# Forming the LoRA-up difference operand in the vector engine's split routine of a Strassen-style adaptive FFN kernel

A Trainium2 kernel in raw Bass, reviewed for correctness before it was run.

## The reference

~~~python
import numpy as np
import jax
import jax.numpy as jnp
def _softmax(x, axis=-1):
    return jax.nn.softmax(x, axis=axis)
def _gelu(x):
    return jax.nn.gelu(x, approximate=True)
def _silu(x):
    return jax.nn.silu(x)
def _sigmoid(x):
    return jax.nn.sigmoid(x)
def _layernorm(x, axis=-1, eps=1e-05):
    m = jnp.mean(x, axis=axis, keepdims=True)
    v = jnp.var(x, axis=axis, keepdims=True)
    return (x - m) / jnp.sqrt(v + eps)
def _scatter_add(tgt, idx, src, axis=0):
    return tgt.at[idx].add(src)
def _segment_sum(src, seg, n):
    return jax.ops.segment_sum(src, seg, n)
kernel_name = 'mk_adaln_ffn_d1_seqx_r4_dd4f9b'
def setup_inputs(seed: int=0):
    np.random.seed(seed)
    _w = jnp.asarray
    def _rec_inputs():
        import jax
        import jax.numpy as jnp
        _rk = jax.random.key(seed)
        x = -0.000125 + 0.9999 * jax.random.normal(jax.random.fold_in(_rk, 1), (8, 256, 1024), jnp.float32)
        _lenS = 256 - jax.random.randint(jax.random.fold_in(_rk, 7), (8,), 0, max(1, 256 // 4) + 1, jnp.int32)
        _lenS2 = 256 - jax.random.randint(jax.random.fold_in(_rk, 8), (8,), 0, max(1, 256 // 4) + 1, jnp.int32)
        itok_B_3_7 = jax.random.randint(jax.random.fold_in(_rk, 11), (8,), 3, 8, jnp.int32)
        return (x, itok_B_3_7)
    x, itok_B_3_7 = _rec_inputs()
    def _L0_cond_setup():
        import jax, jax.numpy as jnp
        import numpy as np
        MAX_LORAS, OUT, IN = (8, 1024, 1024)
        B, S = (4, 512)
        key = jax.random.key(seed)
        k1, k2, k3 = jax.random.split(key, 3)
        x = jax.random.normal(k1, (B, S, IN), dtype=jnp.float32)
        weight = jax.random.normal(k2, (MAX_LORAS, OUT, IN), dtype=jnp.float32) * 0.02
        adapter_ids = jax.random.randint(k3, (B,), 0, MAX_LORAS, dtype=jnp.int32)
        return {'x': x, 'weight': weight, 'adapter_ids': adapter_ids}
    _L0_cond_all = _L0_cond_setup()
    _L0_cond_in = {k: v for k, v in _L0_cond_all.items() if k in ('weight',)}
    del _L0_cond_all
    def _L0_ffn_setup():
        import jax, jax.numpy as jnp
        import numpy as np
        D_IN = 1024
        D_OUT = 1024
        RANK = 16
        NUM_EXPERTS = 8
        TOP_K = 2
        SCALING = 32.0 / RANK
        key = jax.random.key(seed)
        ks = jax.random.split(key, 6)
        x = jax.random.normal(ks[0], (4, 512, D_IN), dtype=jnp.float32)
        W_base = jax.random.normal(ks[1], (D_OUT, D_IN), dtype=jnp.float32) * (1.0 / np.sqrt(D_IN))
        b_base = jax.random.normal(ks[2], (D_OUT,), dtype=jnp.float32) * 0.01
        W_router = jax.random.normal(ks[3], (NUM_EXPERTS, D_IN), dtype=jnp.float32) * 0.01
        A_stack = jax.random.uniform(ks[4], (NUM_EXPERTS, RANK, D_IN), dtype=jnp.float32, minval=-1.0, maxval=1.0) * (1.0 / np.sqrt(D_IN))
        B_stack = jax.random.normal(ks[5], (NUM_EXPERTS, D_OUT, RANK), dtype=jnp.float32) * 0.02
        return {'x': x, 'W_base': W_base, 'b_base': b_base, 'W_router': W_router, 'A_stack': A_stack, 'B_stack': B_stack}
    _L0_ffn_all = _L0_ffn_setup()
    _L0_ffn_in = {k: v for k, v in _L0_ffn_all.items() if k in ('W_base', 'b_base', 'W_router', 'A_stack', 'B_stack')}
    del _L0_ffn_all
    return {'x': x, 'itok_B_3_7': itok_B_3_7, 'L0_cond_weight': _L0_cond_in['weight'], 'L0_ffn_W_base': _L0_ffn_in['W_base'], 'L0_ffn_b_base': _L0_ffn_in['b_base'], 'L0_ffn_W_router': _L0_ffn_in['W_router'], 'L0_ffn_A_stack': _L0_ffn_in['A_stack'], 'L0_ffn_B_stack': _L0_ffn_in['B_stack']}
def reference(x, itok_B_3_7, L0_cond_weight, L0_ffn_W_base, L0_ffn_b_base, L0_ffn_W_router, L0_ffn_A_stack, L0_ffn_B_stack):
    import jax
    import jax.numpy as jnp
    def _L0_cond_ref(x, weight, adapter_ids):
        import jax, jax.numpy as jnp
        import numpy as np
        MAX_LORAS, OUT, IN = (8, 1024, 1024)
        B, S = (4, 512)
        w = weight[adapter_ids]
        return jnp.einsum('bsi,boi->bso', x, w)
    def _L0_ffn_ref(x, W_base, b_base, W_router, A_stack, B_stack):
        import jax, jax.numpy as jnp
        import numpy as np
        D_IN = 1024
        D_OUT = 1024
        RANK = 16
        NUM_EXPERTS = 8
        TOP_K = 2
        SCALING = 32.0 / RANK
        orig_shape = x.shape
        xf = x.reshape(-1, D_IN)
        logits = xf @ W_router.T
        probs = jax.nn.softmax(logits, axis=-1)
        topk_p, topk_i = jax.lax.top_k(probs, TOP_K)
        topk_p = topk_p / jnp.sum(topk_p, axis=-1, keepdims=True)
        combine = jnp.sum(jax.nn.one_hot(topk_i, NUM_EXPERTS, dtype=xf.dtype) * topk_p[..., None], axis=1)
        h = jnp.einsum('nd,erd->ner', xf, A_stack)
        h = h * combine[..., None]
        lora_out = jnp.einsum('ner,eor->no', h, B_stack) * SCALING
        base_out = xf @ W_base.T + b_base
        out = base_out + lora_out
        return out.reshape(orig_shape[:-1] + (D_OUT,))
    x = x + _L0_ffn_ref(_L0_cond_ref(x, L0_cond_weight, itok_B_3_7), L0_ffn_W_base, L0_ffn_b_base, L0_ffn_W_router, L0_ffn_A_stack, L0_ffn_B_stack)
    return x
_drawn_inputs = setup_inputs
def setup_inputs(seed=0):
    import zlib
    import numpy as np
    out = dict(_drawn_inputs(seed))
    spreads = {}
    factors = {'L0_ffn_b_base': 6.611}
    for name, (base, spread) in spreads.items():
        noise = np.random.default_rng([zlib.crc32(name.encode()), seed]).standard_normal(out[name].shape)
        drawn = base * np.exp(spread * noise) if base else spread * noise
        out[name] = jnp.asarray(drawn.astype(out[name].dtype))
    for name, factor in factors.items():
        out[name] = (out[name] * factor).astype(out[name].dtype)
    return out
~~~

## The kernel before

This version passed the check below.

Parts that the change does not touch are left out, as marked.

~~~python
from contextlib import ExitStack
import concourse.bass as bass
import numpy as np
from concourse import mybir
from concourse.alu_op_type import AluOpType as ALU
F32 = mybir.dt.float32
F32R = mybir.dt.float32r
ACT = mybir.ActivationFunctionType
AX = mybir.AxisListType
P = 128
SEQS, TOK, D = 8, 256, 1024
KT = D // P
HT = KT // 2
EXPERTS, RANK = 8, 16
SCALING = 32.0 / RANK
PAIRS = SEQS // 2
PTOK = 2 * TOK
NQ = PTOK // P
GROUPS = 2
GSEQS = SEQS // GROUPS
SLOT = D
RAW = 6
WSLOTS = 4
OUTS = 12
HI, LO = 0, 1
CG = 4
NR = P // CG
C_EXP, C_TRI, C_QUARTER = 0, P, P + EXPERTS * EXPERTS
C_ALL = C_QUARTER + CG
P1, P2, P5, P6, P7, P4, P3 = range(7)
PRODUCTS = 7
R0, R1, R2 = 0, 2, 4
S_FROM = {P1: R0, P2: R1, P5: R1, P6: R1, P7: R0, P4: R2, P3: R1}
QUARTERS = [("A11", R0, (0, 0)), ("A12", R1, (0, 1)), ("A21", R2, (1, 0)), ("A22", R1, (1, 1)),
            ("A22b", R2, (1, 1)), ("A12b", R0, (0, 1))]
STARTS = 4
START = [("x", 0, 0), ("x", 0, 1), ("w", 0, 0), ("w", 0, 1), ("w", 0, 2), ("w", 0, 3)]
X0, X1, W0, W1 = range(STARTS)
ACT_MOVES = [(X0, 0, 4), (X1, 0, 4)]
SP_MOVES = [(W0, 0, 4), (W0, 4, 8), (W1, 0, 4), (W1, 4, 8)]
HI_PIECES = [(X0, 0, 2), (X0, 2, 4), (X1, 0, 2), (X1, 2, 4), (W0, 0, 2), (W0, 2, 4), (W0, 4, 8), (W1, 0, 4),
             (W1, 4, 8)]
LO_PIECES = [(X0, 0, 2), (X0, 2, 4), (X1, 0, 2), (X1, 2, 4), (W0, 0, 4), (W0, 4, 8), (W1, 0, 4), (W1, 4, 8)]
START_STEPS = [(0, 0, 8), (1, 0, 4), (1, 4, 8)]
WARM, WARM_N = 26, 2 * P
END = [(0, TOK), (TOK, PTOK)]
RESIDENT = {(0, 5): [("a", 0, 0)], (2, 5): [("b", 0, 0)]}
# ... lines 48 to 59 left out
def step_splits(s, t):
    items = step_ring(s, t)
    if (s, t) == (2, 6):
        items = items + [("bd", 0, 0)]
    if s % GSEQS == GSEQS - 1 and t >= 4:
        items = items + [("T" if t < 6 else "S", s // GSEQS, (P1, t % 2))]
# ... lines 66 to 94 left out
SPLIT = {key: n + 1 for n, key in enumerate(split_order())}
def sum_order():
    order = [("bd", 0, 0)]
    for g in range(GROUPS):
        for kind, j in (("T", P5), ("S", P5), ("T", P6), ("S", P6), ("T", P7), ("S", P7), ("T", P4), ("S", P3)):
            order += [(kind, g, (j, 0)), (kind, g, (j, 1))]
    return order
SUM = {key: n + 1 for n, key in enumerate(sum_order())}
# ... lines 103 to 118 left out
LOADS = load_order()
LANDED = {}
for _n, (_key, _slot) in enumerate(LOADS):
    LANDED[_key] = (_slot, 16 * sum(q == _slot for _, q in LOADS[:_n + 1]))
def piece_count(pieces, i, k):
    return next(n + 1 for n, (j, a, b) in enumerate(pieces) if j == i and a <= k < b)
def tile_steps(i):
    return KT if START[i][0] == "w" else HT
PASSES = [("t1", m) for m in range(HT)] + [("C11", m) for m in range(HT)] + [("t2", m) for m in range(HT)] + \
# ... lines 128 to 133 left out
OUT_SLOT = {"t1": 0, "C11": 0, "t2": 4, "C12": 4, "t3": 8, "C22": 8, "C21": 0}
OUT_HALF = {"t1": (0, 0), "C11": (0, 0), "t2": (0, 1), "C12": (0, 1), "t3": (1, 1), "C22": (1, 1), "C21": (1, 0)}
def build(nc, x, ids, w_cond, w_base, w_router, lora_a, lora_b, bias, consts, out):
    with ExitStack() as ctx:
        def sb(name, shape, dt=F32):
            return ctx.enter_context(nc.sbuf_tensor(name, shape, dt))
        def psum(name):
            return ctx.enter_context(nc.psum_tensor(name, [P, 512], F32))
        def sem(name):
            return ctx.enter_context(nc.semaphore(name))
        raw = sb("raw", [P, RAW, SLOT])
        x_hl = sb("x_hl", [P, 2, KT, 2, TOK], F32R)
        wc_hl = sb("wc_hl", [P, WSLOTS, 2, KT, P], F32R)
# ... lines 147 to 214 left out
        GATE_STEPS = 17
# ... lines 216 to 242 left out
        def split_src(key):
# ... lines 244 to 248 left out
            else:
                slot = LANDED[("b", 0, 0) if kind == "bd" else key][0]
            v = raw[:, slot].rearrange("p (k n) -> p k n", n=TOK if kind == "x" else P)
            return v[:, 0:HT] if kind == "bd" else v
        def piece(v, i, a, b):
            n = v.shape[1] // tile_steps(i)
# ... lines 255 to 257 left out
        def move_piece(issuer, i, a, b, src):
            issuer.dma_start(piece(raw[:, i], i, a, b), piece(src, i, a, b)).then_inc(piece_in(i, b), 16)
        def moved(i, k):
            return piece_in(i, next(b for j, a, b in ACT_MOVES + SP_MOVES if j == i and a <= k < b))
        @block.sync
        def _(sp):
# ... lines 264 to 276 left out
            def wait_free(key):
# ... lines 278 to 288 left out
                else:
                    sp.wait_ge(lo_done, SPLIT[("bd", 0, 0) if kind == "b" else key])
            in_slot = {}
            for i, a, b in SP_MOVES:
                move_piece(nc.sync, i, a, b, source(START[i]))
            for n, (key, slot) in enumerate(LOADS):
                if n >= STARTS:
                    if slot in in_slot:
                        wait_free(in_slot[slot])
                    nc.sync.dma_start(raw[:, slot], source(key)).then_inc(raw_in[slot], 16)
                in_slot[slot] = key
            g = GROUPS - 1
# ... lines 301 to 353 left out
        def _(act):
            def hi(key):
# ... lines 356 to 358 left out
                elif kind == "S":
                    name = {P1: "A11", P2: "A12", P4: "A22b"}[j[0]]
                    slot, landed = LANDED[name, i, j[1]]
                    act.wait_ge(raw_in[slot], landed)
                elif kind != "T":
                    slot, landed = LANDED[key]
                    act.wait_ge(raw_in[slot], landed)
                if kind == "S" and j[0] >= P5:
                    act.wait_ge(product_done, made(i, j[0] - 2, 2 * j[1] + 1))
                if kind == "T" and j[0] in (P6, P7, P4):
                    act.wait_ge(product_done, made(i, {P6: P1, P7: P2, P4: P5}[j[0]], HT - 1))
                if kind == "x" and i and i % GSEQS == 0:
                    act.wait_ge(product_done, made(i // GSEQS - 1, P6, HT - 1))
                if kind == "x" and i > GSEQS and i % GSEQS == 1:
                    act.wait_ge(product_done, made(i // GSEQS - 1, P7, HT - 1))
                if kind == "w" and i and i % GSEQS == 0 and j < 4:
                    act.wait_ge(product_done, made(i // GSEQS - 1, P4 if j < 2 else P3, 2 * (j % 2) + 1))
                nc.scalar.copy(split_dst(key, HI), split_src(key)).then_inc(hi_done, 1)
            def h_high(p):
                act.wait_ge(h_gated, p + 1)
                nc.scalar.copy(h_hl[:, p % 2, HI], h_sb[:]).then_inc(h_hi, 1)
            def exp_and_h(p):
                act.wait_ge(gate_step, p * GATE_STEPS + 3)
                nc.scalar.activation(expd[:], shifted[:], ACT.Exp).then_inc(exp_done, 1)
                act.wait_ge(h_done, p + 1)
                if p:
                    act.wait_ge(h_split, p)
                nc.scalar.copy(h_sb[:], ps_h[:]).then_inc(h_copied, 1)
            for i, a, b in ACT_MOVES:
                move_piece(nc.scalar, i, a, b, x[START[i][1], START[i][2]])
            for i, a, b in HI_PIECES:
                act.wait_ge(moved(i, b - 1), 16)
                nc.scalar.copy(piece(split_dst(START[i], HI), i, a, b), piece(split_src(START[i]), i, a, b)) \
                    .then_inc(start_hi, 1)
            for key in START[STARTS:]:
                hi(key)
            for g in range(GROUPS):
                stages = base_splits(g)
                for s in range(GSEQS * g, GSEQS * (g + 1)):
                    for t in range(KT):
                        c = s * KT + t + 1
                        if (s, t) == (0, 6):
                            act.wait_ge(consts_in, 16)
                            nc.scalar.copy(expand[:], const_sb[:, C_EXP:C_EXP + P]).then_inc(expand_in, 1)
                        act.wait_ge(cond_done, c)
                        nc.scalar.copy(xc_low[:, t % 2], bank_x[t % HT][:, TOK:]).then_inc(low_copied, 1)
                        if t < KT - 2:
                            for key in step_splits(s, t):
                                hi(key)
                        act.wait_ge(xc_summed, c)
                        nc.scalar.copy(xc_hl[:, t, HI, s % 2 * TOK:(s % 2 + 1) * TOK],
                                       xp[:, s // 2 % 2, t, s % 2 * TOK:(s % 2 + 1) * TOK]).then_inc(xc_hi, 1)
                        for key in late_splits(s, t):
                            hi(key)
                        if s % GSEQS == 2 and t == 2:
                            h_high(2 * g)
                    if s % GSEQS == 1:
                        exp_and_h(2 * g)
                for key in stages["window"][:2]:
                    hi(key)
                for key in stages["window"][2:]:
                    hi(key)
                exp_and_h(2 * g + 1)
                for key in stages[P1]:
                    hi(key)
                h_high(2 * g + 1)
                for j in (P2, P5, P6, P7, P4, P3):
                    for key in stages[j]:
                        hi(key)
        @block.vector
        def _(dve):
            nc.vector.memset(gate_rows[:, 0:WARM_N].bitcast(F32), 0.0).then_inc(warm_clear, 1)
            def lo(key):
                dve.wait_ge(hi_done, SPLIT[key])
                nc.vector.tensor_tensor(split_dst(key, LO), split_src(key), split_dst(key, HI).bitcast(F32),
                                        ALU.subtract).then_inc(lo_done, 1)
            def total(dst, a, b, op):
                nc.vector.tensor_tensor(dst, a, b, op).then_inc(summed, 1)
            def t_sum(j):
                for h in range(2):
                    x11, x21 = half(xp[:, 0, 0:HT], h), half(xp[:, 0, HT:KT], h)
                    x12, x22 = half(xp[:, 1, 0:HT], h), half(xp[:, 1, HT:KT], h)
                    if j == P5:
                        total(x11, x12, x11, ALU.subtract)
                    elif j == P6:
                        total(x11, x22, x11, ALU.subtract)
                    elif j == P7:
                        total(x12, x22, x12, ALU.subtract)
                    else:
                        total(x11, x21, x11, ALU.subtract)
            def s_sum(g, j):
                for h in range(2):
                    r0, r1, r2 = raw[:, R0 + h], raw[:, R1 + h], raw[:, R2 + h]
                    if j == P5:
                        for name in ("A21", "A22"):
                            slot, landed = LANDED[name, g, h]
                            dve.wait_ge(raw_in[slot], landed)
                        total(r1, r2, r1, ALU.add)
                    elif j == P6:
                        total(r1, r1, r0, ALU.subtract)
                    elif j == P7:
                        total(r0, r0, r2, ALU.subtract)
                    else:
                        slot, landed = LANDED["A12b", g, h]
                        dve.wait_ge(raw_in[slot], landed)
                        total(r1, r0, r1, ALU.subtract)
            def first_pass(g, c, m):
                o = OUT_SLOT[c] + m
                j = {"t1": P1, "t2": P6, "t3": P7, "C21": P4}[c]
                i = HT * OUT_HALF[c][0] + m
                dve.wait_ge(product_done, made(g, j, m))
                dve.wait_ge(res_in[o], 16 * (2 * g + (2 if c == "C21" else 1) if o < HT else g + 1))
                nc.vector.scalar_tensor_tensor(out_sb[:, o], bank_x[m][:], bias_sb[:, i:i + 1], out_sb[:, o],
                                               ALU.add, ALU.add).then_inc(pass_done, 1)
            def last_pass(g, c, m):
                o = OUT_SLOT[c] + m
                dve.wait_ge(product_done, made(g, {"C11": P2, "C22": P7, "C12": P3}[c], m))
                dve.wait_ge(pass_done, passed(g, {"C11": "t1", "C22": "t3", "C12": "t2"}[c], m))
                nc.vector.tensor_tensor(out_sb[:, o], bank_y[m][:], out_sb[:, o], ALU.add).then_inc(pass_done, 1)
            def end_passes(g):
                o = OUT_SLOT["C12"] + HT - 1
                dve.wait_ge(end_clear, 1)
                for n, (a, b) in enumerate(END):
                    dve.wait_ge(end_done, n + 1)
                    nc.vector.tensor_tensor(out_sb[:, o, a:b], bank_x[n][:, 0:b - a], out_sb[:, o, a:b], ALU.add) \
                        .then_inc(end_pass, 1)
            def gate_h(p):
                dve.wait_ge(gate_t_done, p + 1)
                dve.wait_ge(h_copied, p + 1)
                nc.vector.tensor_tensor(h_sb[:], h_sb[:], ps_tok[:], ALU.mult).then_inc(h_gated, 1)
            def h_low(p):
                dve.wait_ge(h_hi, p + 1)
                nc.vector.tensor_tensor(h_hl[:, p % 2, LO], h_sb[:], h_hl[:, p % 2, HI].bitcast(F32), ALU.subtract) \
                    .then_inc(h_split, 1)
            def make_gate(p):
                mx, denom, inv, two, inv2 = (stat[:, i] for i in range(5))
                at = [0]
                def chain(ins):
                    at[0] += 1
                    ins.then_inc(gate_step, 1)
                def ready():
                    dve.wait_ge(gate_step, p * GATE_STEPS + at[0])
                def per_token(s):
                    return s[:, :, None].broadcast_to([P, NQ, EXPERTS])
                v4 = [P, NQ, EXPERTS, EXPERTS]
                dve.wait_ge(router_done, p + 1)
                chain(nc.vector.transpose(logit_sb[:].rearrange("p q n -> p (q n)"), ps_logit[:, 0:P]))
                ready()
                chain(nc.vector.tensor_reduce(mx, logit, AX.X, ALU.max))
                ready()
                chain(nc.vector.tensor_tensor(shifted[:], logit, per_token(mx), ALU.subtract))
                dve.wait_ge(exp_done, p + 1)
                chain(nc.vector.tensor_reduce(denom, expd[:], AX.X, ALU.add))
                ready()
                chain(nc.vector.reciprocal(inv, denom))
                ready()
                chain(nc.vector.tensor_tensor(probs[:], expd[:], per_token(inv), ALU.mult))
                ready()
                of_j = probs[:, :, None, :].broadcast_to(v4)
                of_e = probs[:, :, :, None].broadcast_to(v4)
                nc.vector.tensor_tensor(above, of_j, of_e, ALU.is_gt)
                chain(nc.vector.tensor_tensor(equal, of_j, of_e, ALU.is_equal))
                ready()
                if p == 0:
                    dve.wait_ge(consts_in, 16)
                for_q = before[:, None].broadcast_to(v4)
                chain(nc.vector.tensor_tensor(equal, equal, for_q, ALU.mult))
                ready()
                chain(nc.vector.tensor_tensor(above, above, equal, ALU.add))
                ready()
                chain(nc.vector.tensor_reduce(rank[:], above, AX.X, ALU.add))
                ready()
                chain(nc.vector.scalar_tensor_tensor(gate[:], rank[:], 2.0, probs[:], ALU.is_lt, ALU.mult))
                ready()
                chain(nc.vector.tensor_reduce(two, gate[:], AX.X, ALU.add))
                ready()
                chain(nc.vector.reciprocal(inv2, two))
                ready()
                chain(nc.vector.scalar_tensor_tensor(gate[:], gate[:], SCALING, per_token(inv2), ALU.mult, ALU.mult))
                ready()
                if p == 0:
                    dve.wait_ge(gate_clear, 1)
                chain(nc.vector.tensor_copy(gate_hl[:, :, 0:EXPERTS], gate[:]))
                ready()
                chain(nc.vector.tensor_tensor(gate_hl[:, :, EXPERTS:2 * EXPERTS], gate[:],
                                              gate_hl[:, :, 0:EXPERTS].bitcast(F32), ALU.subtract))
                ready()
                chain(nc.vector.transpose(gate_cols, gate_hl[:].bitcast(F32).rearrange("p q n -> p (q n)")))
                ready()
                nc.vector.tensor_tensor(gate_rows[:].rearrange("p (j n) -> p j n", j=CG),
                                        gate_cols[:, None].broadcast_to([P, CG, P]),
                                        quarter[:, :, None].broadcast_to([P, CG, P]), ALU.mult).then_inc(gate_ready, 1)
                assert at[0] == GATE_STEPS
            for i, a, b in LO_PIECES:
                dve.wait_ge(start_hi, piece_count(HI_PIECES, i, b - 1))
                nc.vector.tensor_tensor(piece(split_dst(START[i], LO), i, a, b), piece(split_src(START[i]), i, a, b),
                                        piece(split_dst(START[i], HI), i, a, b).bitcast(F32), ALU.subtract) \
                    .then_inc(start_lo, 1)
            for key in START[STARTS:]:
                lo(key)
            def split(keys):
                for key in keys:
                    if key[0] == "bd":
                        b_raw = raw[:, LANDED["b", 0, 0][0]]
                        n = HT * P
                        total(b_raw[:, 0:n], b_raw[:, 0:n], b_raw[:, n:], ALU.subtract)
                    lo(key)
            for g in range(GROUPS):
                stages = base_splits(g)
                for s in range(GSEQS * g, GSEQS * (g + 1)):
                    for t in range(KT):
                        c = s * KT + t + 1
                        xc = xp[:, s // 2 % 2, t, s % 2 * TOK:(s % 2 + 1) * TOK]
                        dve.wait_ge(low_copied, c)
                        nc.vector.tensor_tensor(xc, bank_x[t % HT][:, 0:TOK], xc_low[:, t % 2], ALU.add) \
                            .then_inc(xc_summed, 1)
                        if t < KT - 2:
                            split(step_splits(s, t))
                        dve.wait_ge(xc_hi, c)
                        nc.vector.tensor_tensor(xc_hl[:, t, LO, s % 2 * TOK:(s % 2 + 1) * TOK], xc,
                                                xc_hl[:, t, HI, s % 2 * TOK:(s % 2 + 1) * TOK].bitcast(F32),
                                                ALU.subtract).then_inc(xc_lo, 1)
                        split(late_splits(s, t))
                        if s % GSEQS == 2 and t == 2:
                            gate_h(2 * g)
                        if s % GSEQS == 2 and t == 3:
                            h_low(2 * g)
                    if s % GSEQS == 1:
                        make_gate(2 * g)
                if g == 0:
                    dve.wait_ge(bias_in, 16)
                for key in stages["window"]:
                    lo(key)
                make_gate(2 * g + 1)
                t_sum(P5)
                for key in stages[P1]:
                    lo(key)
                first_pass(g, "t1", 0)
                s_sum(g, P5)
                first_pass(g, "t1", 1)
                first_pass(g, "t1", 2)
                gate_h(2 * g + 1)
                first_pass(g, "t1", 3)
                for key in stages[P2][:2]:
                    lo(key)
                h_low(2 * g + 1)
                last_pass(g, "C11", 0)
                last_pass(g, "C11", 1)
                t_sum(P6)
                last_pass(g, "C11", 2)
                for key in stages[P2][2:]:
                    lo(key)
                s_sum(g, P6)
                last_pass(g, "C11", 3)
                for key in stages[P5][:2]:
                    lo(key)
                t_sum(P7)
                for key in stages[P5][2:]:
                    lo(key)
                s_sum(g, P7)
                for key in stages[P6][:2]:
                    lo(key)
                first_pass(g, "t2", 0)
                t_sum(P4)
                first_pass(g, "t2", 1)
                for key in stages[P6][2:]:
                    lo(key)
                first_pass(g, "t2", 2)
                first_pass(g, "t2", 3)
                for key in stages[P7]:
                    lo(key)
                first_pass(g, "t3", 0)
                last_pass(g, "C22", 0)
                s_sum(g, P3)
                for m in (1, 2):
                    first_pass(g, "t3", m)
                    last_pass(g, "C22", m)
                for key in stages[P4][:1]:
                    lo(key)
                first_pass(g, "t3", 3)
                last_pass(g, "C22", 3)
                for key in stages[P4][1:2]:
                    lo(key)
                first_pass(g, "C21", 0)
                for key in stages[P4][2:]:
                    lo(key)
                first_pass(g, "C21", 1)
                first_pass(g, "C21", 2)
                first_pass(g, "C21", 3)
                last = g == GROUPS - 1
                if last:
                    o = OUT_SLOT["C12"] + HT - 1
                    dve.wait_ge(pass_done, passed(g, "t2", HT - 1))
                    nc.vector.tensor_tensor(out_sb[:, o], bank_y[HT - 1][:], out_sb[:, o], ALU.add).then_inc(end_clear, 1)
                for key in stages[P3][:2]:
                    lo(key)
                last_pass(g, "C12", 0)
                last_pass(g, "C12", 1)
                for key in stages[P3][2:3]:
                    lo(key)
                last_pass(g, "C12", 2)
                if last:
                    end_passes(g)
                else:
                    last_pass(g, "C12", 3)
                for key in stages[P3][3:]:
                    lo(key)
        @block.tensor
        def _(pe):
            def product(ps, w_hi, w_lo, v_hi, v_lo, start, stop, resumed=False):
                nc.tensor.matmul(ps, w_hi, v_hi, start=start, stop=False, skip_group_check=resumed)
                nc.tensor.matmul(ps, w_hi, v_lo, start=False, stop=False, skip_group_check=resumed)
                return nc.tensor.matmul(ps, w_lo, v_hi, start=False, stop=stop, skip_group_check=resumed)
            def cond_bank(s, t):
                c = s * KT + t
                if s % GSEQS == 0 and t < HT:
                    if s:
                        pe.wait_ge(pass_done, passed(s // GSEQS - 1, "C21", t))
                else:
                    pe.wait_ge(xc_summed, c - HT + 1)
                return bank_x[t % HT]
            def wide(ps, s, t, k, stop=False):
                return nc.tensor.matmul(ps[:], wc_hl[:, slot_of(s, t), HI, k], x_hl[:, s % 2, k].rearrange("p h n -> p (h n)"),
                                        start=(k == 0), stop=stop)
            def narrow(ps, s, t, k, stop=False):
                return nc.tensor.matmul(ps[:, TOK:], wc_hl[:, slot_of(s, t), LO, k], x_hl[:, s % 2, k, HI],
                                        start=False, stop=stop)
            def first_cond():
                for t, a, b in START_STEPS:
                    w, ps = (W0, W1)[t], bank_x[t]
                    for k in range(a, b):
                        pe.wait_ge(start_hi, piece_count(HI_PIECES, w, k))
                        pe.wait_ge(start_lo, piece_count(LO_PIECES, X0 if k < HT else X1, k % HT))
                        wide(ps, 0, t, k)
                    for k in range(a, b):
                        pe.wait_ge(start_lo, piece_count(LO_PIECES, w, k))
                        mm = narrow(ps, 0, t, k, stop=(k == KT - 1))
                    if b == KT:
                        mm.then_inc(cond_done, 1)
            def cond(s, t):
                u = t + 1
                pe.wait_ge(hi_done, SPLIT["w", s, t])
                if t == 0:
                    pe.wait_ge(lo_done, SPLIT["x", s, 0])
                    pe.wait_ge(lo_done, SPLIT["x", s, 1])
                ps = cond_bank(s, t)
                for k in range(KT):
                    wide(ps, s, t, k)
                pe.wait_ge(hi_done, SPLIT["w", s, u])
                ps_u = cond_bank(s, u)
                wide(ps_u, s, u, 0)
                pe.wait_ge(lo_done, SPLIT["w", s, t])
                for k in range(KT):
                    mm = narrow(ps, s, t, k, stop=(k == KT - 1))
                mm.then_inc(cond_done, 1)
                pe.wait_ge(lo_done, SPLIT["w", s, u])
                for k in range(KT):
                    narrow(ps_u, s, u, k)
                for k in range(1, KT):
                    mm = wide(ps_u, s, u, k, stop=(k == KT - 1))
                mm.then_inc(cond_done, 1)
            def router(p):
                if p == 0:
                    pe.wait_ge(wr_in, 16)
                if p == 2:
                    pe.wait_ge(pass_done, passed(0, "C12", HT - 1))
                for k in range(KT):
                    if k == 0 or k >= KT - 2:
                        pe.wait_ge(xc_summed, p * (2 * KT) + KT + (KT - 2 if k == 0 else k + 1))
                    for j in range(CG):
                        mm = nc.tensor.matmul(ps_logit[j * NR:(j + 1) * NR, 0:P], wr_sb[:, k],
                                              xp[:, p % 2, k, j * P:(j + 1) * P],
                                              start=(k == 0), stop=(k == KT - 1), tile_position=(0, j * NR))
                mm.then_inc(router_done, 1)
            def lora_down(p):
                if p == 0:
                    pe.wait_ge(lo_done, SPLIT["a", 0, 0])
                for k in range(KT):
                    if k == 0 or k >= KT - 2:
                        pe.wait_ge(xc_lo, p * (2 * KT) + KT + (KT - 2 if k == 0 else k + 1))
                    mm = product(ps_h[:], a_hl[:, HI, k], a_hl[:, LO, k], xc_hl[:, k, HI], xc_hl[:, k, LO],
                                 k == 0, k == KT - 1)
                mm.then_inc(h_done, 1)
            def gate_to_rows(p):
                if p == 0:
                    pe.wait_ge(expand_in, 1)
                pe.wait_ge(gate_ready, p + 1)
                nc.tensor.matmul(ps_tok[:], expand[:], gate_rows[:], start=True, stop=True).then_inc(gate_t_done, 1)
            def lora_up(ps, i, n):
                return product(ps, b_hl[:, HI, i], b_hl[:, LO, i], h_hl[:, n, HI], h_hl[:, n, LO], False, True,
                               resumed=True)
            def wait_bank(g, j, m):
                if j == P2 and m == 0:
                    pe.wait_ge(gate_ready, 2 * g + 2)
                elif j == P2 and m == 1:
                    pe.wait_ge(h_copied, 2 * g + 2)
                elif j == P2 and m == 3:
                    pe.wait_ge(h_gated, 2 * g + 2)
                elif j in (P5, P6, P7, P4, P3):
                    pe.wait_ge(pass_done, passed(g, {P5: "C11", P6: "t1", P7: "t2", P4: "t3", P3: "C22"}[j], m))
            def end_tile(g):
                w, v = pair_of(g, P3) + 1, t_buffer(P3)
                for n, (a, b) in enumerate(END):
                    pe.wait_ge(pass_done, passed(g, "C21", n))
                    ps = bank_x[n][:, 0:b - a]
                    for k in range(HT):
                        i = HT + k
# ... lines 766 to 770 left out
            def second(g, j):
# ... lines 772 to 774 left out
                for m in range(HT):
# ... lines 776 to 788 left out
                    if j == P2:
                        if m == 0:
                            pe.wait_ge(lo_done, SPLIT["bd", 0, 0])
                        mm = lora_up(bank_y[m][:], m, 0)
                    if j == P7:
# ... lines 794 to 820 left out
def kernel(x, itok_B_3_7, L0_cond_weight, L0_ffn_W_base, L0_ffn_b_base, L0_ffn_W_router, L0_ffn_A_stack,
# ... lines 822 to 853 left out
    args = [nc.dram_tensor(n, a.shape, mybir.dt.from_np(a.dtype), kind="ExternalInput").ap()
            for n, a in arrays.items()]
    out = nc.dram_tensor("out", (PAIRS, KT, P, PTOK), F32, kind="ExternalOutput").ap()
# ... lines 857 to 860 left out
~~~

## The change

The kernel needs the stacked LoRA-up matrix both as it is ("b") and as the difference of its two halves ("bd"), each split into a high and a low float32r part. The change forms the difference in place in the raw slot as soon as the low part of "b" has been taken, one step before "bd" is split. The scalar engine then finds `summed` already raised when it reaches "bd", and need not wait for the vector engine to come round to the subtraction.

~~~diff
--- before.py
+++ after.py
@@ -557,13 +557,13 @@
             for key in START[STARTS:]:
                 lo(key)
             def split(keys):
                 for key in keys:
-                    if key[0] == "bd":
-                        b_raw = raw[:, LANDED["b", 0, 0][0]]
+                    lo(key)
+                    if key[0] == "b":
+                        b_raw = raw[:, LANDED[key][0]]
                         n = HT * P
                         total(b_raw[:, 0:n], b_raw[:, 0:n], b_raw[:, n:], ALU.subtract)
-                    lo(key)
             for g in range(GROUPS):
                 stages = base_splits(g)
                 for s in range(GSEQS * g, GSEQS * (g + 1)):
                     for t in range(KT):
~~~

## The check

The check is the build for the chip, then a run in the instruction-level simulator with its race detector on. The run must end, and the outputs must be finite and agree with the reference within bounds. The ways it can end:

A. it passes
B. a data race: two accesses to the same memory (SBUF, PSUM or DRAM) that nothing orders, a PSUM bank conflict among them
C. a semaphore race: a wait that different increments can meet, or an increment or clear that is not ordered with a wait and can change what the wait sees
D. deadlock or hang: instructions wait on each other for ever, whether the build finds the cycle, the simulator stops, or the run times out
E. NaN or inf turns up in an output or on the way
F. wrong values: finite, but they differ from the reference by more than the check allows
G. a read of memory that was never written or still holds another tile's data, or an access out of bounds
H. the build refuses the kernel: no space, an operand or instruction that the hardware rules do not allow, or a check of the builder such as low-precision accumulation
I. the chip stops the program with an error

## The review, before the run

**What moves.** DVE previously ran `total(...)` on receiving the key "bd" at step (2, 6), then `lo(bd)`. It now runs `lo(b)`, then `total(...)`, at the step that splits "b" ((2, 5) in `RESIDENT`). `lo(bd)` runs alone later. The view is the same: `LANDED[key][0]` with key ("b", 0, 0) is the old index.

**Does "b" reach `split`?** If "b" were split by a plain `lo(key)` loop, the sum would never be issued and ACT would stop at "bd". The plain loops cover `START[STARTS:]` (two w keys), `stages["window"]` and the product stages. `RESIDENT` places "b" at s = 2, t = 5. With `t < KT - 2` (5 < 6), this goes through `split(step_splits(s, t))`. `step_ring` is not shown, but "b" must precede "bd" at (2, 6). Only one key has kind "b", so the sum is issued once.

**`summed` counts.** `sum_order` begins with ("bd", 0, 0), so its target is 1. The first `t_sum` comes after the sequence loop of group 0, so the moved `total` is still increment 1. Later targets do not shift, and all increments come from DVE in order.

**raw slot of b.**
- DMA write to `total`: ACT waits `raw_in` for "b" and copies. DVE's `lo(b)` waits `hi_done >= SPLIT[b]`, so the landing is ordered before `total`.
- ACT's read in `hi(b)` against the overwrite: the same `hi_done` wait precedes `total`.
- `total` to `hi(bd)`: "bd" has no `LANDED` entry, so the unshown first branch of `hi` must wait on `summed`. `lo(bd)` then waits `hi_done >= SPLIT[bd]`, which closes the same-engine read-after-write through ACT.
- Refill: SP waits `lo_done` at `SPLIT[("bd", 0, 0) if kind == "b" else key]`, so the slot is held until `lo(bd)` ends.

**Least trusted place.** `lo(b)` reads the whole slot, and the very next DVE instruction overwrites its first half with no semaphore between them. This is a write after a read on one in-order streaming engine. `total` reads nothing that `lo(b)` wrote, so the stale-read hazard the Trainium skill's VectorE page measures does not apply.

`base_splits` is not shown; on this reading `stages[P2][2:]` must hold the splits of S for P5, which read `raw[:, R1 + h]`. They would then be followed at once by `s_sum(g, P6)`, whose `total(r1, r1, r0, ...)` would overwrite those slots without a wait. There, if so, one instruction would stand between each read and its overwrite; here there is none. That leaves a small residue for a race report.

**Ordering lost on ACT.** The `summed` wait at (2, 6) used to tell ACT that DVE had passed its low splits of that step. It now shows only that `lo(b)` and the sum are done. Before its late splits at (2, 6), ACT has still passed `act.wait_ge(xc_summed, c)`, which covers all DVE work of (2, 5). `hi(bd)` writes only the "bd" high part. Even if its place overlapped that of "b", `lo(b)` is complete. The next ACT write, `xc_low[:, 1]` at (2, 7), replaces data DVE read at (2, 5), also covered. Other steps have no `summed` wait and passed.

**Deadlock.** `total` carries no wait, and its increment moves earlier. ACT's "bd" wait depends only on DVE work already behind it. No cycle is added.

**Values.** The low part of "b" is taken from unmodified raw data. Then the first half becomes first minus second, exactly as before. `hi(b)` has already finished. Nothing else reads raw "b" between the two steps.

**Build, shapes, uninitialised reads.** The instruction and its operands are unchanged. Both halves are `HT * P` = 512 columns of a 1024-column slot, fully written by one DMA.

Chances: A 93%, B 3%, C 0.5%, D 1.5%, E 0.3%, F 1%, G 0.3%, H 0.3%, I 0.1%.

Forecast: A

## The result

The version failed with a data race.

~~~text
RaceCondition: Single-core race (core 0)
WRITE(raw) without proper synchronization with prior op READ(raw) which is DVE instruction #105, but this WRITE is only synchronized with DVE instructions through #99.
Prior Instruction I-1591 : DVE TensorTensor wait:S[hi_done]>=32 out=[dt.float32r@b_hl_set+1536:[[3072, 128], [1, 1024]]] in=[dt.float32@raw_set+5120:[[6144, 128], [1, 1024]], dt.float32@b_hl_set:[[3072, 128], [1, 1024]]] op=AluOpType.subtract  update:S[lo_done]++1
Current Instruction I-1592 : DVE TensorTensor out=[dt.float32@raw_set+5120:[[6144, 128], [1, 512]]] in=[dt.float32@raw_set+5120:[[6144, 128], [1, 512]], dt.float32@raw_set+5632:[[6144, 128], [1, 512]]] op=AluOpType.subtract  update:S[summed]++1
~~~

## The repair

A later version passed the same check. Against the failing version:

~~~diff
--- before.py
+++ after.py
@@ -554,18 +554,19 @@
                 nc.vector.tensor_tensor(piece(split_dst(START[i], LO), i, a, b), piece(split_src(START[i]), i, a, b),
                                         piece(split_dst(START[i], HI), i, a, b).bitcast(F32), ALU.subtract) \
                     .then_inc(start_lo, 1)
             for key in START[STARTS:]:
                 lo(key)
             def split(keys):
                 for key in keys:
                     lo(key)
                     if key[0] == "b":
+                        dve.wait_ge(lo_done, SPLIT[key])
                         b_raw = raw[:, LANDED[key][0]]
                         n = HT * P
                         total(b_raw[:, 0:n], b_raw[:, 0:n], b_raw[:, n:], ALU.subtract)
             for g in range(GROUPS):
                 stages = base_splits(g)
                 for s in range(GSEQS * g, GSEQS * (g + 1)):
                     for t in range(KT):
                         c = s * KT + t + 1
                         xc = xp[:, s // 2 % 2, t, s % 2 * TOK:(s % 2 + 1) * TOK]
~~~

## Why

The fault is two adjacent instructions in `split`. For the key ("b", 0, 0) the changed code runs `lo(key)` and then, with no wait between, `total(b_raw[:, 0:n], b_raw[:, 0:n], b_raw[:, n:], ALU.subtract)`.

The tool's two instructions match these lines. I-1591 subtracts into `b_hl_set+1536`, waits `S[hi_done]>=32` and raises `lo_done`, so it is `lo(b)`, with `SPLIT[key]` equal to 32. It reads 1024 columns from `raw_set+5120`, and 5120 is 5 * 1024, so this is slot 5. I-1592 has no wait, raises `summed`, and writes 512 columns from the same start. The first half of the slot is therefore read by one DVE instruction and overwritten by the next.

The detector does not count issue order on DVE as ordering for this pair. It credits the write with DVE instructions through #99 only, and the read is #105. A wait that covers the read must come after the read has been issued and must depend on its completion. The nearest wait ahead of the write, `dve.wait_ge(hi_done, SPLIT[key])`, stands before the read. It orders ACT's copy of the slot before the overwrite, and the report names no ACT access.

The earlier version ran the same `total` only on reaching "bd" at (2, 6). `RESIDENT` lists "b" under (2, 5), so on DVE the two were separated by `dve.wait_ge(xc_hi, c)` with c = 22 and `dve.wait_ge(low_copied, c)` with c = 23. The DVE loop calls `split(step_splits(s, t))` under `if t < KT - 2`, so "bd" at (2, 6) must have come through `late_splits`, which puts a third wait between them: `dve.wait_ge(xc_hi, c)` with c = 23.

The first does not cover the read by itself. ACT raises `xc_hi` after waiting for `xc_summed` of the same step, and DVE issues that sum before the step's splits. The third does: ACT raises that `xc_hi` after `act.wait_ge(xc_summed, c)` with c = 23, and DVE raises that `xc_summed` with the sum of (2, 6), which it issues after `lo(b)`. The report counts ordering as DVE instructions "through" a number, so a wait that depends on this later DVE instruction takes in `lo(b)` as well. Whether the second wait also covered the read depends on lines left out.

The repair is one line, `dve.wait_ge(lo_done, SPLIT[key])`, placed between the read and the overwrite. `lo(b)` raises `lo_done` on completion, and a value of 32 includes that increment. DVE therefore cannot start `total` until the read of slot 5 has finished.

This is a real ordering and not only a way to quiet the check. It cannot block, because the instruction it waits for is already issued and needs nothing from later DVE code. The repaired version passed. The rest of the diff is context.

One matter stays open. If `stages[P2][2:]` holds the splits of S for P5, as the review supposed, then `s_sum(g, P6)` overwrites slots that a split read shortly before, also without a wait of its own. That code is unchanged in the version that passed. `base_splits` is left out, so neither the contents of that stage nor what orders it can be told for certain. The splits of S for P5 may as well stand in `stages[P2][:2]`, which the waits of `h_low` and `last_pass` follow before `s_sum(g, P6)`.

## On a chip

Harm on a chip looks unlikely but is not excluded. The Trainium skill's VectorE page says the next DVE instruction normally does not start until the pipe empties, but that one which is not held starts earlier and that this gap is no data-visibility fence; its measured stale cases are reads after writes. No measurement of a write after a read like this one is shown, so the checker's objection is the only demonstrated effect.

## The review in hindsight

The review found the exact pair, stated that no semaphore lay between, called it the least trusted place, and still gave B 3%. The step that went wrong is "This is a write after a read on one in-order streaming engine." It took issue order on DVE as enough for the race detector, which nothing shown supported. That the measured hazard is a read after a write does not clear the opposite order.

The second support, "The version that passed relies on the same program order", rested on what `stages[P2][2:]` "must hold", which could not be read. The review also noted that, on its supposition, one instruction would stand between there and none here, then discounted the difference.

It had a paragraph "Ordering lost on ACT" but none for DVE. Comparing the two orders on DVE shows it: `xc_hi` and `low_copied` waits stood between `lo(b)` and `total` before, and none after. `make_gate`, which puts `ready()` between its dependent DVE steps, shows that this kernel does not lean on issue order there.

The report names neither the counts, the slot refill nor the ACT-side ordering, and the repaired version, which keeps them, passed.

## What to carry to other kernels

When a change moves an in-place update next to the last reader of the same buffer on the same engine, list the waits that used to stand between the two and check whether any that remains depends on the reader's completion. Program order on DVE did not satisfy this race detector for a write directly after a read; a wait on the reader's own completion semaphore did. A wait placed before the reader, such as the one on `hi_done`, orders other engines' accesses and says nothing of the reader itself.
